# A change to a kernel

A Trainium2 kernel in Tile for eight cores. Each change is traced through the code before it is run; then its result is given, and at the end why.

## The inputs

From the reference program:

~~~python
kernel_name = 'mk_decoder_preln_d1_seqx_r8_06e241'
~~~

The reference program's inputs, by name, type and shape, before any split over the cores:

~~~text
x: bfloat16 [32, 64, 256]
ctx_1024: bfloat16 [32, 64, 128]
L0_attn_Wq: bfloat16 [256, 2048]
L0_attn_Wk: bfloat16 [256, 2048]
L0_attn_Wv: bfloat16 [256, 2048]
L0_attn_Ww: bfloat16 [256, 2048]
L0_attn_cq: bfloat16 [2048, 4]
L0_attn_ck: bfloat16 [2048, 4]
L0_attn_cv: bfloat16 [2048, 4]
L0_attn_Wf1: bfloat16 [256, 128]
L0_attn_Wf2: bfloat16 [128, 2048]
L0_attn_Wb: bfloat16 [256, 16]
L0_attn_Wg1: bfloat16 [256, 128]
L0_attn_Wg2: bfloat16 [128, 2048]
L0_attn_bg2: bfloat16 [2048]
L0_attn_norm_w: bfloat16 [128]
L0_attn_Wo: bfloat16 [2048, 256]
L0_xattn_Wq: bfloat16 [256, 2048]
L0_xattn_Wk: bfloat16 [128, 2048]
L0_xattn_Wv: bfloat16 [128, 2048]
L0_xattn_Wo: bfloat16 [2048, 256]
L0_xattn_gq: bfloat16 [128]
L0_xattn_gk: bfloat16 [128]
L0_ffn_gate_w: bfloat16 [8, 256]
L0_ffn_expert_w: bfloat16 [8, 256, 256]
L0_ffn_expert_b: bfloat16 [8, 256]
~~~

## The kernel

This version passes the check below.

~~~python
from contextlib import ExitStack
import ml_dtypes
import numpy as np
from concourse import mybir
import concourse.bass as bass
from concourse.kernels.custom_comms.mesh import tile_mesh_allgather_device
BF = mybir.dt.bfloat16
F16 = mybir.dt.float16
F32 = mybir.dt.float32
F32R = mybir.dt.float32r
U16 = mybir.dt.uint16
ACT = mybir.ActivationFunctionType
ALU = mybir.AluOpType
AX = mybir.AxisListType
CAP = 1.0e30
SCALE = 128 ** -0.5
def input_shard_spec():
    c = ("core_a", "core_b", "hbm")
    return {"x": (c, None, None), "ctx_1024": (c, None, None)}
def _consts():
    idx = np.arange(128)
    b, s = idx // 64, idx % 64
    ch = s // 32
    same = (b[:, None] == b[None, :]) & (ch[:, None] == ch[None, :])
    ident = np.eye(128)
    m1 = np.where(same, np.where(idx[:, None] <= idx[None, :], 0.5, -0.5), 0.0)
    rb, rh, rs = idx // 64, (idx % 64) // 32, idx % 32
    base = np.where(
        b[:, None] == rb[None, :],
        np.where(s[:, None] >= 32, -0.5, np.where(s[:, None] > rs[None, :], -1.0, 0.0)),
        0.0,
    )
    sel = (b[:, None] == rb[None, :]) & (s[:, None] == rs[None, :])
    mask1 = (same & (idx[:, None] <= idx[None, :])) * 1.0
    ch_, cb_ = idx // 64, (idx % 64) // 32
    mask2 = ((rh[:, None] == ch_[None, :]) & (rb[:, None] == cb_[None, :])) * 1.0
    a = (rh[None, :] == 0) * 1.0
    cat = np.concatenate(
        [ident, m1, base * a, base * (1 - a), sel * a, sel * (1 - a), np.ones((128, 128))], axis=1
    ).astype(ml_dtypes.bfloat16)
    f = np.concatenate([np.eye(128), mask1 * SCALE, mask2 * SCALE], axis=1).astype(np.float32)
    pm = np.concatenate([np.tile(mask1, (1, 4)), np.tile(mask2, (1, 2))], axis=1).astype(np.uint16)
    return cat, pm, f
def kernel(tc, ins, outs):
    nc = tc.nc
    V, S, G, T = nc.vector, nc.scalar, nc.gpsimd, nc.tensor
    out = outs[0]
    cat, pm, fc = _consts()
    cat_d = nc.inline_tensor(cat, name="kc_cat")
    pm_d = nc.inline_tensor(pm, name="kc_pm")
    fc_d = nc.inline_tensor(fc, name="kc_f")
    with ExitStack() as st:
        cp = st.enter_context(tc.tile_pool(name="const", bufs=1))
        wp = st.enter_context(tc.tile_pool(name="work", bufs=2))
        psA = st.enter_context(tc.tile_pool(name="psA", bufs=2, space=bass.MemoryType.PSUM))
        psB = st.enter_context(tc.tile_pool(name="psB", bufs=2, space=bass.MemoryType.PSUM))
        psC = st.enter_context(tc.tile_pool(name="psC", bufs=3, space=bass.MemoryType.PSUM))
        ps2 = st.enter_context(tc.tile_pool(name="ps2", bufs=1, space=bass.MemoryType.PSUM))
        def mkpt(pool, tag):
            def f(name, dt=F32):
                n = 512 if dt in (F32, F32R) else 1024
                return pool.tile([128, n], dt, tag=tag, name=name + tag)
            return f
        ptA, ptB, ptC = mkpt(psA, "A"), mkpt(psB, "B"), mkpt(psC, "C")
        pts = (ptA, ptB)
        def merge(*gens):
            gens = list(gens)
            while gens:
                for g in list(gens):
                    try:
                        next(g)
                    except StopIteration:
                        gens.remove(g)
                yield
        def run(*gens):
            gens = [list(g) if isinstance(g, tuple) else [g, 1] for g in gens]
            while gens:
                for g in list(gens):
                    for _ in range(g[1]):
                        try:
                            next(g[0])
                        except StopIteration:
                            gens.remove(g)
                            break
        def P(shape, dt, name, tag=None):
            return cp.tile(shape, dt, name=name, tag=tag or name)
        def W(shape, dt, name, tag=None):
            return wp.tile(shape, dt, name=name, tag=tag or name)
        def W3(shape, dt, name, tag=None):
            return wp.tile(shape, dt, name=name, tag=tag or name, bufs=2)
        def W4(shape, dt, name):
            return wp.tile(shape, dt, name=name, tag=name, bufs=3)
        last_ln = [None]
        last_T = {}
        def act(o, i, f, **kw):
            ins_ = S.activation(o, i, f, **kw)
            if f in (ACT.Exp, ACT.Tanh, ACT.Silu):
                tc.add_manual_dep(ins_.ins, last_ln[0].ins.name,
                                  mybir.DependencyInfo(mybir.DependencyClass.NoSync, mybir.DependencyReason.DATA), reason="table order")
            if f == ACT.Silu:
                last_ln[0] = ins_
            return ins_
        mhalf = P([128, 8], F32, "mhalf")
        G.memset(mhalf[:], -0.5)
        S.preload_act_table_set("softplus")
        xs = P([128, 2, 256], BF, "xs")
        nc.sync.dma_start(out=xs[:], in_=ins["x"][:, :, :].rearrange("b s d -> (b s) d").rearrange("(a p) d -> p a d", p=128))
        cst = P([128, 896], BF, "cst")
        nc.scalar.dma_start(out=cst[:], in_=cat_d[:, :])
        ident, m1, m2a, m2b, sela, selb, ones = [cst[:, i * 128:(i + 1) * 128] for i in range(7)]
        def ld2(key, n, name):
            t = P([128, 2, n], BF, name)
            nc.sync.dma_start(out=t[:], in_=ins[key][:, :].rearrange("(a p) n -> p a n", p=128))
            return t
        wf1 = ld2("L0_attn_Wf1", 128, "wf1")
        wf2 = W([128, 2048], BF, "wf2", "ex")
        nc.sync.dma_start(out=wf2[:], in_=ins["L0_attn_Wf2"][:, :])
        cr = W([16, 3, 512], BF, "cr", "E")
        for i, k in enumerate(("cv", "ck", "cq")):
            nc.scalar.dma_start(out=cr[:, i, :], in_=ins["L0_attn_" + k][:, :].rearrange("(h p) i -> h (p i)", p=128))
        br = P([16, 128], BF, "br")
        nc.scalar.dma_start(out=br[:], in_=ins["L0_attn_bg2"][:].rearrange("(h p) -> h p", p=128))
        wq = [{k: W([128, 2, 512], BF, "W" + k) for k in "wkqv"} for _ in range(4)]
        def loadW(r):
            for k in "wkqv":
                nc.sync.dma_start(out=wq[r][k][:], in_=ins["L0_attn_W" + k][:, r * 512:(r + 1) * 512].rearrange("(a p) n -> p a n", p=128))
        wg1 = ld2("L0_attn_Wg1", 128, "wg1")
        wb = ld2("L0_attn_Wb", 16, "wb")
        loadW(0)
        cx = P([128, 2, 128], BF, "cx")
        nc.sync.dma_start(out=cx[:], in_=ins["ctx_1024"][:, :, :].rearrange("b s d -> (b s) d").rearrange("(a p) d -> p a d", p=128))
        xwkv = P([128, 2, 2048], BF, "xwkv")
        nc.sync.dma_start(out=xwkv[:, 0], in_=ins["L0_xattn_Wk"][:, :])
        wg2 = [W([128, 512], BF, "wg2") for _ in range(4)]
        def loadg(r):
            nc.sync.dma_start(out=wg2[r][:], in_=ins["L0_attn_Wg2"][:, r * 512:(r + 1) * 512])
        loadg(0)
        fcs = P([128, 384], F32, "fcs")
        nc.sync.dma_start(out=fcs[:], in_=fc_d[:, :])
        eyef, mk1, mk2 = fcs[:, 0:128], fcs[:, 128:256], fcs[:, 256:384]
        vr = P([3, 128], BF, "vr")
        for i, k in enumerate(("L0_attn_norm_w", "L0_xattn_gq", "L0_xattn_gk")):
            nc.sync.dma_start(out=vr[i:i + 1, :], in_=ins[k][:].rearrange("(a p) -> a p", a=1))
        pmk = P([128, 768], U16, "pmk")
        nc.sync.dma_start(out=pmk[:], in_=pm_d[:, :])
        loadW(1)
        loadg(1)
        wo = P([128, 16, 256], BF, "wo")
        nc.sync.dma_start(out=wo[:], in_=ins["L0_attn_Wo"][:, :].rearrange("(h p) n -> p h n", p=128))
        xwk, xwv = xwkv[:, 0], xwkv[:, 1]
        xwq = [W([128, 2, 512], BF, "xwq", "W" + k) for k in "wkqv"]
        raw = P([128, 2, 16, 128], F16, "raw")
        l = P([128, 2, 2048], F16, "l")
        xwo = P([128, 16, 256], BF, "xwo", "l")
        eb = P([8, 256], BF, "eb")
        gw8 = P([8, 256], BF, "gw8")
        def late_loads(r):
            if r == 1:
                nc.sync.dma_start(out=xwkv[:, 1], in_=ins["L0_xattn_Wv"][:, :])
                nc.sync.dma_start(out=eb[:], in_=ins["L0_ffn_expert_b"][:, :])
                nc.sync.dma_start(out=gw8[:], in_=ins["L0_ffn_gate_w"][:, :])
            if r in (1, 2):
                loadW(r + 1)
                loadg(r + 1)
            if r == 3:
                for c in range(4):
                    nc.sync.dma_start(out=xwq[c][:], in_=ins["L0_xattn_Wq"][:, c * 512:(c + 1) * 512].rearrange("(a p) n -> p a n", p=128))
        one = P([128, 1], F32, "one")
        V.memset(one[:], 1.0)
        def layernorm(src, dst, a, tag):
            s6 = W([128, 6], F32, "s6" + tag)
            mv = W([128, 2], F32, "mv" + tag)
            V.bn_stats(s6[:], src)
            V.bn_aggr(mv[:], s6[:])
            V.tensor_scalar(mv[:, 1:2], mv[:, 1:2], 1e-5, None, op0=ALU.add)
            yield
            G.tensor_tensor(mv[:, 1:2], mv[:, 1:2], mhalf[:, 0:1], op=ALU.pow)
            V.tensor_scalar(dst, src, mv[:, 0:1], mv[:, 1:2], op0=ALU.subtract, op1=ALU.mult)
        def keep_warm(src, n):
            p = ptC("warm")
            for _ in range(n):
                T.matmul(p[:], id16[:], src, start=True, stop=True)
        def transpose_tok(hn, d, a):
            p = pts[a]("ptr", F16)
            for k in range(2):
                T.transpose(p[:, k * 128:(k + 1) * 128], hn[:, k * 128:(k + 1) * 128], id16[:])
            V.tensor_copy(d[:, :, a * 128:(a + 1) * 128], p[:, 0:256].rearrange("p (k t) -> p k t", k=2))
        id16 = P([128, 128], F16, "id16")
        V.tensor_copy(id16[:], ident)
        hT = P([128, 2, 256], F16, "hT")
        def ln1(a):
            hn = W([128, 256], F16, "hn")
            yield from layernorm(xs[:, a, :], hn[:], a, "1")
            transpose_tok(hn, hT, a)
        for _ in merge(ln1(0), ln1(1)):
            pass
        def rank1(w, name):
            p = ptC("pr" + name)
            for k in range(2):
                T.matmul(p[:, 0:256], w[:, k, :], hT[:, k, :], start=(k == 0), stop=(k == 1))
            d = P([128, 256], F16, name)
            V.tensor_copy(d[:], p[:, 0:256])
            return d
        f1T = rank1(wf1, "f1T")
        for c in range(4):
            for a in range(2):
                sl = slice(c * 512, (c + 1) * 512)
                p = pts[a]("pz")
                T.matmul(p[:], f1T[:, a * 128:(a + 1) * 128], wf2[:, sl], start=True, stop=True)
                last_ln[0] = S.activation(l[:, a, sl], p[:], ACT.Softplus, scale=-1.0)
        cw = {}
        for i, k in enumerate(("cv", "ck", "cq")):
            p = ptC("pcw", BF)
            v = cr[:, i, :].rearrange("h (p i) -> h i p", i=4)
            for j in range(4):
                T.transpose(p[:, j * 16:(j + 1) * 16], v[:, j, :], ident[0:16, 0:16])
            cw[k] = P([128, 16, 4], BF, "cw" + k)
            V.tensor_scalar(cw[k][:], p[:, 0:64].rearrange("p (i h) -> p h i", i=4), 0.5, None, op0=ALU.mult)
        pv_ = ptC("pvec", BF)
        T.transpose(pv_[:, 0:16], br[:], ident[0:16, 0:16])
        T.transpose(pv_[:, 16:19], vr[:], ident[0:3, 0:3])
        bgh = P([128, 16], F32, "bgh")
        V.tensor_scalar(bgh[:], pv_[:, 0:16], 0.5, None, op0=ALU.mult)
        nrm = P([128, 4], F32, "nrm")
        V.tensor_copy(nrm[:, 0:3], pv_[:, 16:19])
        V.tensor_scalar(nrm[:, 3:4], nrm[:, 1:2], nrm[:, 2:3], SCALE, op0=ALU.mult, op1=ALU.mult)
        nw, gqk = nrm[:, 0:1], nrm[:, 3:4]
        g1T = rank1(wg1, "g1T")
        pb = ptC("pb")
        for a in range(2):
            for k in range(2):
                T.matmul(pb[:, a * 16:(a + 1) * 16], hT[:, k, a * 128:(a + 1) * 128], wb[:, k, :], start=(k == 0), stop=(k == 1))
        beta = P([128, 2, 16], F32, "beta")
        bv = beta[:].rearrange("p a h -> p (a h)")
        act(bv, pb[:, 0:32], ACT.Tanh, scale=0.5)
        V.tensor_scalar(bv, bv, 0.5, 0.5, op0=ALU.mult, op1=ALU.add)
        pads = []
        for i in range(4):
            t = P([128, 2, 4, 68], F16, f"pad{i}")
            V.memset(t[:], 0.0)
            pads.append(t)
        npad = [0]
        c1 = P([128, 2, 16], F32, "c1")
        c1b = P([128, 2, 16], F16, "c1b")
        c2 = P([128, 2, 8], F32, "c2")
        rd = {}
        CW = {"w": "cv", "v": "cv", "q": "cq", "k": "ck"}
        def conv_round(r):
            qk = {k: W3([128, 4, 256], F16, "c" + k) for k in "wkqv"}
            gT = W3([128, 4, 256], F16, "gT")
            sub = {k: W3([128, 2, 4, 2, 32], F16, "sub" + k) for k in "wkv"}
            tk = {k: (W3([128, 4, 2, 128], F16, "t" + k), W3([128, 2, 2, 128], F16, "u" + k)) for k in "wv"}
            rd[r] = (qk, gT, sub, tk)
            hs = slice(r * 4, r * 4 + 4)
            rn = W([128, 2, 4], F32, "rn")
            diags = {}
            def mkdiag(hp, k):
                h0 = r * 4 + hp * 2
                d = diags[hp, k] = W([128, 8, 128], BF, "dg" + k)
                G.affine_select(
                    d[:], cw[k][:, h0:h0 + 2, :].rearrange("p h i -> p (h i)").unsqueeze(2).to_broadcast([128, 8, 128]),
                    pattern=[[0, 8], [-1, 128]], compare_op=ALU.is_equal, fill=0.0, base=0, channel_multiplier=1)
            def proj(hp, k):
                p = ptC("pp")
                for j in range(2):
                    for kk in range(2):
                        T.matmul(p[:, j * 256:(j + 1) * 256], wq[r][k][:, kk, (hp * 2 + j) * 128:(hp * 2 + j + 1) * 128], hT[:, kk, :],
                                 start=(kk == 0), stop=(kk == 1))
                pad = pads[npad[0] % 4]
                npad[0] += 1
                src = p[:].rearrange("p (j b t) -> p j b t", j=2, b=4)
                if r == 0 or k == "q":
                    V.tensor_copy(pad[:, :, :, 4:68], src)
                else:
                    S.activation(pad[:, :, :, 4:68], src, ACT.Copy)
                return pad
            def taps(hp, k, pad):
                pc = ptC("pc")
                for j in range(2):
                    for i in range(4):
                        T.matmul(pc[:, j * 256:(j + 1) * 256], diags[hp, CW[k]][:, j * 4 + i, :], pad[:, j, :, 1 + i:65 + i],
                                 start=(i == 0), stop=(i == 3))
                qv = qk[k][:, hp * 2:hp * 2 + 2, :].rearrange("p h t -> p (h t)")
                if r == 0:
                    act(qv, pc[:], ACT.Silu, scale=2.0)
                else:
                    th = W([128, 512], F32, "th")
                    act(th[:], pc[:], ACT.Tanh)
                    V.scalar_tensor_tensor(qv, th[:], 1.0, pc[:], op0=ALU.add, op1=ALU.mult)
                if k in sub:
                    G.tensor_copy(sub[k][:, hp], qk[k][:, hp * 2:hp * 2 + 2, :].rearrange("p j (b t) -> p b j t", b=4)[:, :, :, 0:32])
                if k in tk:
                    nc.sync.dma_start_transpose(tk[k][0][:, hp * 2:hp * 2 + 2].rearrange("p j a c -> p (j a) c"),
                                                qk[k][:, hp * 2:hp * 2 + 2, :].rearrange("p j t -> p (j t)"))
                    nc.sync.dma_start_transpose(tk[k][1][:, hp], sub[k][:, hp].rearrange("p b j t -> p (b j t)"))
            def ssq(hp):
                w2 = W([128, 2, 256], BF, "w2")
                V.tensor_tensor(w2[:], qk["w"][:, hp * 2:hp * 2 + 2, :], qk["w"][:, hp * 2:hp * 2 + 2, :], op=ALU.mult)
                pss = ptC("pss")
                for a in range(2):
                    for j in range(2):
                        c = a * 2 + j
                        T.matmul(pss[:, c:c + 1], w2[:, j, a * 128:(a + 1) * 128], ones[:, 0:1], start=True, stop=True)
                V.tensor_scalar(rn[:, :, hp * 2:hp * 2 + 2], pss[:, 0:4].rearrange("p (a j) -> p a j", a=2), 1e-6, None, op0=ALU.add)
            def gate(hp):
                p = ptC("pg")
                for j in range(2):
                    T.matmul(p[:, j * 256:(j + 1) * 256], wg2[r][:, (hp * 2 + j) * 128:(hp * 2 + j + 1) * 128], g1T[:], start=True, stop=True)
                for j in range(2):
                    h = r * 4 + hp * 2 + j
                    act(gT[:, hp * 2 + j, :], p[:, j * 256:(j + 1) * 256], ACT.Tanh, scale=0.5, bias=bgh[:, h:h + 1])
                gv = gT[:, hp * 2:hp * 2 + 2, :].rearrange("p h t -> p (h t)")
                G.tensor_scalar(gv, gv, 0.5, 0.5, op0=ALU.mult, op1=ALU.add)
            units = [(hp, k) for hp in range(2) for k in "wkqv"]
            prev = None
            for n, (hp, k) in enumerate(units):
                if k == "w":
                    for kk in ("cv", "ck", "cq"):
                        mkdiag(hp, kk)
                pad = proj(hp, k)
                if prev is not None:
                    taps(*prev)
                    if prev[1] == "k":
                        ssq(prev[0])
                prev = (hp, k, pad)
                if n == 1:
                    late_loads(r)
                yield
            taps(*prev)
            yield
            rv = rn[:].rearrange("p a h -> p (a h)")
            G.tensor_tensor(rv, rv, mhalf[:, 0:8], op=ALU.pow)
            G.tensor_tensor(c1[:, :, hs], rn[:], beta[:, :, hs], op=ALU.mult)
            G.tensor_copy(c1b[:, :, hs], c1[:, :, hs])
            gate(0)
            yield
            pc2 = ptC("pc2")
            cpair = c1b[:, :, hs].rearrange("p a (g j) -> p a g j", j=2)
            T.matmul(pc2[:, 0:4], sela, cpair[:, :, :, 0], start=True, stop=False)
            T.matmul(pc2[:, 0:4], selb, cpair[:, :, :, 1], start=False, stop=True)
            V.tensor_copy(c2[:, :, r * 2:r * 2 + 2], pc2[:, 0:4].rearrange("p (a g) -> p a g", a=2))
            gate(1)
            yield
        zp = []
        for i in range(2):
            a2 = P([128, 4, 128], F32R, f"a2m{i}")
            r2 = P([128, 4, 128], F16, f"r2m{i}")
            r1 = P([128, 4, 128], F16, f"r1m{i}")
            V.memset(a2[:].bitcast(F32), 0.0)
            V.memset(r2[:], 0.0)
            V.memset(r1[:], 0.0)
            zp.append((a2, r2, r1))
        mk2x = P([128, 4, 2, 32], F32, "mk2x")
        for g in range(2):
            V.tensor_copy(mk2x[:, 2 * g:2 * g + 2], mk2.rearrange("p (j b t) -> p j b t", j=2, b=2))
        acc1 = ps2.tile([128, 2, 256], F32, name="acc1", tag="acc")
        for a in range(2):
            T.matmul(acc1[:, a, :], ident, xs[:, a, :], start=(a == 0), stop=(a == 1), skip_group_check=True)
        nz = [0]
        def half2(ap):
            return ap.rearrange("p g (b t) -> p g b t", b=2)[:, :, :, 32:64]
        def attn_group(r, a):
            qk, gT, sub, tk = rd[r]
            pt = pts[a]
            h0 = r * 4
            hs = slice(h0, h0 + 4)
            sl = slice(h0 * 128, (h0 + 4) * 128)
            tok = slice(a * 128, (a + 1) * 128)
            a2m, r2m, r1m = zp[a]
            def pair0(k, g):
                return sub[k][:, g, 2 * a:2 * a + 2].rearrange("p b j t -> p (b j t)")
            lh = l[:, a, sl].rearrange("p (g j m) -> p g j m", g=2, j=2)
            px = pt("px")
            T.matmul(px[:], m1, l[:, a, sl], start=True, stop=True)
            px2 = pt("px2")
            T.matmul(px2[:, 0:256], m2a, lh[:, :, 0, :], start=True, stop=False)
            T.matmul(px2[:, 0:256], m2b, lh[:, :, 1, :], start=False, stop=True)
            yield
            for g in range(2):
                T.matmul(px2[:, 256 + g * 128:384 + g * 128], pair0("k", g), half2(qk["q"][:, 2 * g:2 * g + 2, tok]), start=True, stop=True,
                         skip_group_check=True)
            pA = pt("pA")
            for h in range(4):
                T.matmul(pA[:, h * 128:(h + 1) * 128], qk["k"][:, h, tok], qk["q"][:, h, tok], start=True, stop=True)
            A1 = W([128, 512], F32R, "A1")
            V.tensor_tensor(A1[:].rearrange("p (h t) -> p h t", h=4), pA[:].rearrange("p (h t) -> p h t", h=4),
                            mk1.unsqueeze(1).to_broadcast([128, 4, 128]), op=ALU.mult)
            V.tensor_tensor(half2(a2m[:]), px2[:, 256:512].rearrange("p (g b t) -> p g b t", g=4, b=2),
                            mk2x[:], op=ALU.mult)
            ex = W([128, 2, 512], F32, "ex")
            act(ex[:, 0, :], px[:], ACT.Exp)
            ex2 = W([128, 256], F32, "ex2")
            act(ex2[:], px2[:, 0:256], ACT.Exp)
            act(ex[:, 1, :], px[:], ACT.Exp, scale=-1.0)
            G.tensor_scalar(ex[:, 1, :], ex[:, 1, :], CAP, None, op0=ALU.min)
            yield
            E = W([128, 768], F32R, "E")
            V.tensor_scalar(ex[:, 0, :], ex[:, 0, :], CAP, None, op0=ALU.min)
            for h in range(4):
                V.scalar_tensor_tensor(E[:, h * 128:(h + 1) * 128], ex[:, 0, h * 128:(h + 1) * 128], c1[:, a, h0 + h:h0 + h + 1],
                                       tk["w"][0][:, h, a], op0=ALU.mult, op1=ALU.mult)
            for g in range(2):
                V.scalar_tensor_tensor(E[:, 512 + g * 128:640 + g * 128], ex2[:, g * 128:(g + 1) * 128], c2[:, a, r * 2 + g:r * 2 + g + 1],
                                       tk["w"][1][:, g, a], op0=ALU.mult, op1=ALU.mult)
            yield
            pS = pt("pS")
            for h in range(4):
                o = pS[:, h * 128:(h + 1) * 128]
                T.matmul(o, A1[:, h * 128:(h + 1) * 128], E[:, h * 128:(h + 1) * 128], start=True, stop=False)
                T.matmul(o, a2m[:, h, :], E[:, 512 + (h // 2) * 128:640 + (h // 2) * 128], start=False, stop=True)
            sc = W([128, 4, 128], F32, "sc")
            mx = W([128, 4], F32, "mx")
            for h in range(4):
                V.tensor_tensor_reduce(sc[:, h, :], ex[:, 1, h * 128:(h + 1) * 128], pS[:, h * 128:(h + 1) * 128], 1.0, -3.0e38,
                                       ALU.mult, ALU.max, mx[:, h:h + 1])
            yield
            V.tensor_scalar(mx[:], mx[:], -1.0, None, op0=ALU.mult)
            sm = W([128, 4], F32, "sm")
            aw = W([128, 4, 128], F16, "aw")
            for h in range(4):
                act(aw[:, h, :], sc[:, h, :], ACT.Exp, bias=mx[:, h:h + 1], accum_out=sm[:, h:h + 1])
            yield
            ET = W([128, 768], F32R, "ET")
            for lo, hi in ((0, 512), (512, 768)):
                pET = pt("pET")
                for c in range(lo, hi, 128):
                    T.transpose(pET[:, c - lo:c - lo + 128], E[:, c:c + 128].bitcast(F32), eyef)
                S.activation(ET[:, lo:hi], pET[:, 0:hi - lo], ACT.Copy)
            yield
            Pt = W([128, 512], F32R, "Pt")
            V.tensor_tensor(Pt[:], ex[:, 1, :], aw[:].rearrange("p h t -> p (h t)"), op=ALU.mult)
            pPT = pt("pPT")
            for h in range(4):
                T.transpose(pPT[:, h * 128:(h + 1) * 128], Pt[:, h * 128:(h + 1) * 128].bitcast(F32), eyef)
            PT = W([128, 4, 128], F32R, "PT")
            S.activation(PT[:].rearrange("p h t -> p (h t)"), pPT[:], ACT.Copy)
            yield
            pR = pt("pR")
            for h in range(4):
                T.matmul(pR[:, h * 128:(h + 1) * 128], ET[:, h * 128:(h + 1) * 128], PT[:, h, :], start=True, stop=True)
            pR2 = pt("pR2")
            for g in range(2):
                T.matmul(pR2[:, g * 128:(g + 1) * 128], ET[:, 512 + g * 128:640 + g * 128], half2(PT[:, 2 * g:2 * g + 2, :]), start=True, stop=True)
            V.copy_predicated(r1m[:].rearrange("p h t -> p (h t)"), pmk[:, 0:512], pR[:])
            V.tensor_tensor(half2(r2m[:]), pR2[:, 0:256].rearrange("p (g b t) -> p g b t", g=4, b=2),
                            pmk[:, 512:768].rearrange("p (g b t) -> p g b t", g=4, b=2), op=ALU.mult)
            yield
            pO = pt("pO")
            for h in range(4):
                o = pO[:, h * 128:(h + 1) * 128]
                T.matmul(o, r1m[:, h, :], tk["v"][0][:, h, a], start=True, stop=False)
                T.matmul(o, r2m[:, h, :], tk["v"][1][:, h // 2, a], start=False, stop=True)
            ss = W([128, 8], F32, "ss")
            for h in range(4):
                S.activation(W([128, 128], BF, "sqj")[:], pO[:, h * 128:(h + 1) * 128], ACT.Square, accum_out=ss[:, h:h + 1])
            yield
            G.tensor_tensor(ss[:, 4:8], sm[:], sm[:], op=ALU.mult)
            G.tensor_scalar(ss[:, 4:8], ss[:, 4:8], 1e-5, None, op0=ALU.mult)
            V.scalar_tensor_tensor(ss[:, 0:4], ss[:, 0:4], 1.0 / 128, ss[:, 4:8], op0=ALU.mult, op1=ALU.add)
            G.tensor_tensor(ss[:, 0:4], ss[:, 0:4], mhalf[:, 0:4], op=ALU.pow)
            og = W([128, 4, 128], F16, "og")
            V.tensor_tensor(og[:], pO[:].rearrange("p (h d) -> p h d", h=4), ss[:, 0:4].unsqueeze(2).to_broadcast([128, 4, 128]), op=ALU.mult)
            yield
            pOT = pt("pOT", F16)
            for h in range(4):
                T.transpose(pOT[:, h * 128:(h + 1) * 128], og[:, h, :], id16[:])
            oT = last_T["o"] = W([128, 4, 128], F16, "oT")
            V.scalar_tensor_tensor(oT[:], pOT[:, 0:512].rearrange("p (h t) -> p h t", h=4), nw, gT[:, :, tok], op0=ALU.mult, op1=ALU.mult)
            for h in range(4):
                T.matmul(acc1[:, a, :], oT[:, h, :], wo[:, h0 + h, :], start=False, stop=(r == 3 and h == 3),
                         skip_group_check=True)
        kx = P([128, 16, 256], F16, "kx")
        vT = P([128, 16, 256], F16, "vT", "vx")
        cT = P([128, 256], BF, "cT")
        kr = P([128, 2, 16], F32, "kr")
        def key_sums():
            pcx = ptB("pcx", BF)
            for a in range(2):
                T.transpose(pcx[:, a * 128:(a + 1) * 128], cx[:, a, :], ident)
            V.tensor_copy(cT[:], pcx[:, 0:256])
            for c in range(4):
                for a in range(2):
                    p = ptB("pkx")
                    T.matmul(p[:], cT[:, a * 128:(a + 1) * 128], xwk[:, c * 512:(c + 1) * 512], start=True, stop=True)
                    S.activation(raw[:, a, c * 4:c * 4 + 4].rearrange("p h d -> p (h d)"), p[:], ACT.Copy)
                    for h in range(c * 4, c * 4 + 4):
                        V.tensor_tensor_reduce(W([128, 128], BF, "kj")[:], raw[:, a, h], raw[:, a, h], 1.0 / 128, 1e-5, ALU.mult, ALU.add, kr[:, a, h:h + 1])
                    if c % 2:
                        krs = kr[:, a, (c - 1) * 4:(c + 1) * 4]
                        G.tensor_tensor(krs, krs, mhalf[:, 0:8], op=ALU.pow)
                    yield
        def keys():
            for c in range(4):
                for a in range(2):
                    kn = raw[:, a, c * 4:c * 4 + 4]
                    V.tensor_tensor(kn, kn, kr[:, a, c * 4:c * 4 + 4].unsqueeze(2).to_broadcast([128, 4, 128]), op=ALU.mult)
                    pk = ptC("pkT", F16)
                    for h in range(4):
                        T.transpose(pk[:, h * 128:(h + 1) * 128], kn[:, h, :], id16[:])
                    S.activation(kx[:, c * 4:c * 4 + 4, a * 128:(a + 1) * 128], pk[:, 0:512].rearrange("p (h t) -> p h t", h=4), ACT.Copy, scale=gqk)
                    if a:
                        yield
        gwT = P([128, 2, 8], F32, "gwT")
        def values():
            pgw = ptC("pgw", BF)
            for k in range(2):
                T.transpose(pgw[:, k * 8:(k + 1) * 8], gw8[:, k * 128:(k + 1) * 128], ident[0:8, 0:8])
            V.tensor_copy(gwT[:].rearrange("p k e -> p (k e)"), pgw[:, 0:16])
            for h in range(0, 16, 2):
                p = ptC("pvT")
                for j in range(2):
                    T.matmul(p[:, j * 256:(j + 1) * 256], xwv[:, (h + j) * 128:(h + j + 1) * 128], cT[:], start=True, stop=True)
                S.activation(vT[:, h:h + 2, :].rearrange("p h s -> p (h s)"), p[:], ACT.Copy)
                if h % 4:
                    yield
        vw = []
        def value_out():
            nc.sync.dma_start(out=xwo[:], in_=ins["L0_xattn_Wo"][:, :].rearrange("(h p) n -> p h n", p=128))
            tags = ["dgcv", "dgck", "dgcq"] * 2 + ["Wk", "Wv"]
            for half in range(2):
                for b in range(4):
                    t = W([128, 4, 256], F16, "vw", tags[half * 4 + b])
                    vw.append(t)
                    for g in range(0, 4, 2):
                        p = ptC("pvw")
                        for i in range(2):
                            for j in range(2):
                                h = (half * 4 + g + i) * 2 + j
                                T.matmul(p[64 * j:64 * j + 64, i * 256:(i + 1) * 256], vT[:, h, b * 64:(b + 1) * 64], xwo[:, h, :], start=True, stop=True)
                        o = t[:, g:g + 2, :].rearrange("p g n -> p (g n)")
                        if g:
                            V.tensor_copy(o, p[:])
                        else:
                            S.activation(o, p[:], ACT.Copy)
                    if b % 2:
                        yield
        ew = P([128, 8, 2, 256], BF, "ew", "xwkv")
        def load_late():
            nc.sync.dma_start(out=ew[:], in_=ins["L0_ffn_expert_w"][:, :, :].rearrange("e (a p) n -> p e a n", p=128))
            yield
        h2T = [P([128, 2, 128], F16, f"h2T{a}") for a in range(2)]
        qx = [None, None]
        rq = P([128, 2, 16], F32, "rq")
        def ln2(a):
            hn2 = W([128, 256], F16, "hn2", "hn")
            yield from layernorm(acc1[:, a, :], hn2[:], a, "2")
            p = pts[a]("ptr2", F16)
            for k in range(2):
                T.transpose(p[:, k * 128:(k + 1) * 128], hn2[:, k * 128:(k + 1) * 128], id16[:])
            V.tensor_copy(h2T[a][:], p[:, 0:256].rearrange("p (k t) -> p k t", k=2))
            yield
        def qx_half(hh, a):
            h0 = hh * 8
            q2s = []
            for hq in range(2):
                p = ptC("pqx")
                for j in range(4):
                    h = h0 + hq * 4 + j
                    for k in range(2):
                        T.matmul(p[:, j * 128:(j + 1) * 128], xwq[h // 4][:, k, (h % 4) * 128:(h % 4) * 128 + 128], h2T[a][:, k, :], start=(k == 0), stop=(k == 1))
                qv = qx[a][:, h0 + hq * 4:h0 + hq * 4 + 4, :]
                S.activation(qv.rearrange("p h t -> p (h t)"), p[:], ACT.Copy)
                q2 = W([128, 4, 128], BF, "q2", "sq")
                if hh:
                    S.activation(q2[:].rearrange("p h t -> p (h t)"), p[:], ACT.Square)
                else:
                    V.tensor_tensor(q2[:], qv, qv, op=ALU.mult)
                q2s.append(q2)
                yield
            pq1 = pts[a]("pq1")
            for c in range(8):
                T.matmul(pq1[:, c:c + 1], q2s[c // 4][:, c % 4, :], ones[:, 0:1], start=True, stop=True)
            rqs = rq[:, a, h0:h0 + 8]
            V.tensor_scalar(rqs, pq1[:, 0:8], 1.0 / 128, 1e-5, op0=ALU.mult, op1=ALU.add)
            G.tensor_tensor(rqs, rqs, mhalf[:, 0:8], op=ALU.pow)
            yield
        def xunit(hh, a):
            h0 = hh * 8
            pt = pts[a] if hh == 0 else ptC
            p = pt("psx")
            for b in range(2):
                for h in range(8):
                    T.matmul(p[64 * b:64 * b + 64, h * 64:(h + 1) * 64], qx[a][:, h0 + h, b * 64:b * 64 + 64],
                             kx[:, h0 + h, (2 * a + b) * 64:(2 * a + b) * 64 + 64], start=True, stop=True)
            pv3 = p[:].rearrange("p (h s) -> p h s", h=8)
            mx = W4([128, 8], F32, "mxx")
            V.tensor_reduce(mx[:], pv3, axis=AX.X, op=ALU.max)
            yield
            rqs = rq[:, a, h0:h0 + 8]
            ax = W3([128, 8, 64], F16, "ax", "ck")
            sm = W4([128, 8], F32, "smx")
            if hh == 0 or a == 0:
                s3 = W3([128, 8, 64], F32, "s3", "cw")
                V.tensor_tensor(s3[:], pv3, mx[:].unsqueeze(2).to_broadcast([128, 8, 64]), op=ALU.subtract)
                V.tensor_tensor(s3[:], s3[:], rqs.unsqueeze(2).to_broadcast([128, 8, 64]), op=ALU.mult)
                act(ax[:], s3[:], ACT.Exp)
                yield
                V.tensor_reduce(sm[:], ax[:], axis=AX.X, op=ALU.add)
            else:
                G.tensor_tensor(mx[:], mx[:], rqs, op=ALU.mult)
                G.tensor_scalar(mx[:], mx[:], -1.0, None, op0=ALU.mult)
                for h in range(8):
                    act(ax[:, h, :], pv3[:, h, :], ACT.Exp, scale=rqs[:, h:h + 1], bias=mx[:, h:h + 1], accum_out=sm[:, h:h + 1])
                yield
            V.reciprocal(sm[:], sm[:])
            V.tensor_tensor(ax[:], ax[:], sm[:].unsqueeze(2).to_broadcast([128, 8, 64]), op=ALU.mult)
            yield
            pT = pt("pxT", F16)
            for g in range(4):
                T.transpose(pT[:, g * 128:(g + 1) * 128], ax[:, 2 * g:2 * g + 2, :].rearrange("p h s -> p (h s)"), id16[:])
            aT = W3([128, 4, 128], F16, "aT", "cq")
            V.tensor_copy(aT[:].rearrange("p g t -> p (g t)"), pT[:, 0:512])
            last_T["x"] = aT
            yield from until("vw")
            yield
            for g in range(4):
                for b in range(2):
                    T.matmul(acc1[64 * b:64 * b + 64, a, :], aT[:, g, b * 64:(b + 1) * 64], vw[hh * 4 + 2 * a + b][:, g, :], start=False, stop=(hh == 1 and g == 3),
                             skip_group_check=True)
        def chain(*gens):
            for g in gens:
                yield from g
        def until(*keys):
            while not done.issuperset(keys):
                yield
        def mark(key, gen, later=0):
            while True:
                if later:
                    with tc.high_priority(offset=-later):
                        more = next(gen, done)
                else:
                    more = next(gen, done)
                if more is done:
                    break
                yield
            done.add(key)
        done = set()
        def xstream(a):
            qx[a] = W([128, 16, 128], F16, "qx", "ex")
            yield from ln2(a)
            yield from qx_half(0, a)
            yield from until("keys")
            yield from merge(xunit(0, a), chain(qx_half(1, a), xunit(1, a)))
        h3T = P([128, 2, 2, 128], F16, "h3T")
        fin = [P([128, 256], BF, "fin%d" % a) for a in range(2)]
        def ffn(a):
            pt = pts[a]
            h3 = W([128, 256], F32, "h3", "A1")
            yield from layernorm(acc1[:, a, :], h3[:], a, "3")
            yield
            p = pt("p3")
            for k in range(2):
                T.transpose(p[:, k * 128:(k + 1) * 128], h3[:, k * 128:(k + 1) * 128], eyef)
            h3f = W([128, 2, 128], F32, "h3f", "PT")
            V.tensor_copy(h3f[:].rearrange("p k t -> p (k t)"), p[:, 0:256])
            S.activation(h3T[:, a].rearrange("p k t -> p (k t)"), p[:, 0:256], ACT.Copy)
            pl = pt("pl")[:, 0:8]
            for k in range(2):
                T.matmul(pl, h3f[:, k, :], gwT[:, k, :], start=(k == 0), stop=(k == 1))
            pys_ = []
            def py():
                pys = (pt if len(pys_) == 3 or (a and len(pys_) == 1) else ptC)("py")
                e2 = len(pys_)
                for k in range(2):
                    T.matmul(pys[:], h3T[:, a, k, :], ew[:, 2 * e2:2 * e2 + 2, k, :], start=(k == 0), stop=(k == 1))
                pys_.append(pys)
            if a == 0:
                yield
                yield
            py()
            py()
            for e2 in range(4):
                yield
                if e2 and e2 < 3:
                    py()
                pys = pys_[e2]
                if e2 == 0:
                    m8 = W([128, 8], F32, "m8")
                    V.max(m8[:], pl)
                    hm = W([128, 1], F32, "hm")
                    V.tensor_scalar(hm[:], m8[:, 0:1], m8[:, 1:2], -0.5, op0=ALU.add, op1=ALU.mult)
                    tg = W([128, 8], F32, "tg")
                    act(tg[:], pl, ACT.Tanh, bias=hm[:])
                    gt = W([128, 8], F32, "gt")
                    V.tensor_scalar(gt[:], pl, m8[:, 1:2], 0.5, op0=ALU.is_ge, op1=ALU.mult)
                    V.scalar_tensor_tensor(gt[:], tg[:], 1.0, gt[:], op0=ALU.add, op1=ALU.mult)
                for j in range(2):
                    e = e2 * 2 + j
                    ye = wp.tile([128, 256], F16, name="ye", tag="ye", bufs=4)
                    if (e2 + a) % 2:
                        V.tensor_scalar(ye[:], pys[:, j * 256:(j + 1) * 256], gt[:, e:e + 1], None, op0=ALU.mult)
                    else:
                        S.activation(ye[:], pys[:, j * 256:(j + 1) * 256], ACT.Copy, scale=gt[:, e:e + 1])
                    T.matmul(acc1[:, a, :], id16[:], ye[:], start=False, stop=False, skip_group_check=True)
                if e2 == 1:
                    pgt = pt("pgt")[:, 0:128]
                    T.transpose(pgt[0:8, :], gt[:], eyef)
                    gtT = W([8, 128], F16, "gtT")
                    V.tensor_copy(gtT[:], pgt[0:8, :])
                    T.matmul(acc1[:, a, :], gtT[:], eb[:], start=False, stop=False, skip_group_check=True)
            yield
            S.activation(fin[a][:], acc1[:, a, :], ACT.Copy)
        run(conv_round(0), mark("sums", key_sums(), 100))
        def stream(a):
            for r in range(4):
                yield from until(*(["conv%d" % r] if r else []))
                yield from attn_group(r, a)
            done.add(("attn", a))
            yield from until(("attn", 0), ("attn", 1))
            if a:
                keep_warm(last_T["o"][:].rearrange("p h t -> p (h t)"), 5)
            yield from xstream(a)
            done.add(("x", a))
            yield from until(("x", 0), ("x", 1))
            if a:
                keep_warm(last_T["x"][:].rearrange("p h t -> p (h t)"), 5)
            yield from ffn(a)
        run(stream(0), stream(1),
            chain(*[mark("conv%d" % r, conv_round(r)) for r in range(1, 4)], mark("keys", keys(), 150), mark("values", values(), 150), load_late(), mark("vw", value_out(), 150)))
        of = out[:, :, :].rearrange("b s d -> (b s) d").rearrange("(r a p) d -> a p r d", a=2, p=128)
        for a in (1, 0):
            every = P([128, 8, 256], BF, "every%d" % a, ("kx", "vx")[a])
            tile_mesh_allgather_device(tc, every[:], fin[a][:], "R p f -> S p R f", replica_groups=[list(range(8))], stream="gather%d" % a)
            nc.sync.dma_start(out=of[a], in_=every[:])
~~~

## The check

Each version is built for the chip and then run in the instruction-level simulator with its race detector on. The run must end, and the outputs must be finite and agree with the reference within bounds. A version can fail by a data race, a semaphore race, a deadlock, NaN or inf, wrong values, a read of memory that it has not written, or a refusal by the build. The simulator fills memory that was never written with NaN and refuses most reads of bytes that still belong to an earlier tile. Tile gives a tile its slot at its first write; tiles of one tag take their slots in the order in which the code first writes them, while other ready work may be reordered; a deadlock over slots is found when the kernel is built. The race detector takes semaphore waits and drains, with what follows from them, as order. Queue order serves between TensorE's matmuls and transposes, except in the row-tile case below; on another engine it does not order a compute instruction's write after an earlier compute instruction's read, whatever the distance. It also counts as data races, when nothing orders them, two engines on one PSUM bank and 32-partition quadrant, reads included; two matmuls from different row tiles of one tiling mode into one bank and quadrant; and two Pool instructions in which different Q7 cores both read or both write the same 16 partitions, the cores being counted from each operand's start partition. A wait on an engine's compute instruction covers its earlier compute instructions. Most reads of SBUF or PSUM bytes last written under another tensor's name are refused, padding included.

## Change 1, to the kernel above

~~~diff
--- before.py
+++ after.py
@@ -129,8 +129,9 @@
         loadW(0)
         cx = P([128, 2, 128], BF, "cx")
         nc.sync.dma_start(out=cx[:], in_=ins["ctx_1024"][:, :, :].rearrange("b s d -> (b s) d").rearrange("(a p) d -> p a d", p=128))
-        xwkv = P([128, 2, 2048], BF, "xwkv")
-        nc.sync.dma_start(out=xwkv[:, 0], in_=ins["L0_xattn_Wk"][:, :])
+        xwk = P([128, 2048], BF, "xwk")
+        xwv = P([128, 2048], BF, "xwv")
+        nc.sync.dma_start(out=xwk[:], in_=ins["L0_xattn_Wk"][:, :])
         wg2 = [W([128, 512], BF, "wg2") for _ in range(4)]
         def loadg(r):
             nc.sync.dma_start(out=wg2[r][:], in_=ins["L0_attn_Wg2"][:, r * 512:(r + 1) * 512])
@@ -147,16 +148,17 @@
         loadg(1)
         wo = P([128, 16, 256], BF, "wo")
         nc.sync.dma_start(out=wo[:], in_=ins["L0_attn_Wo"][:, :].rearrange("(h p) n -> p h n", p=128))
-        xwk, xwv = xwkv[:, 0], xwkv[:, 1]
+        nc.sync.dma_start(out=xwv[:], in_=ins["L0_xattn_Wv"][:, :])
         xwq = [W([128, 2, 512], BF, "xwq", "W" + k) for k in "wkqv"]
         raw = P([128, 2, 16, 128], F16, "raw")
         l = P([128, 2, 2048], F16, "l")
-        xwo = P([128, 16, 256], BF, "xwo", "l")
+        xwo = [P([128, 8, 256], BF, "xwo%d" % i, ("xwk", None)[i]) for i in range(2)]
         eb = P([8, 256], BF, "eb")
         gw8 = P([8, 256], BF, "gw8")
         def late_loads(r):
             if r == 1:
-                nc.sync.dma_start(out=xwkv[:, 1], in_=ins["L0_xattn_Wv"][:, :])
+                for i in range(2):
+                    nc.sync.dma_start(out=xwo[i][:], in_=ins["L0_xattn_Wo"][i * 1024:(i + 1) * 1024, :].rearrange("(h p) n -> p h n", p=128))
                 nc.sync.dma_start(out=eb[:], in_=ins["L0_ffn_expert_b"][:, :])
                 nc.sync.dma_start(out=gw8[:], in_=ins["L0_ffn_gate_w"][:, :])
             if r in (1, 2):
@@ -502,10 +504,6 @@
                         yield
         gwT = P([128, 2, 8], F32, "gwT")
         def values():
-            pgw = ptC("pgw", BF)
-            for k in range(2):
-                T.transpose(pgw[:, k * 8:(k + 1) * 8], gw8[:, k * 128:(k + 1) * 128], ident[0:8, 0:8])
-            V.tensor_copy(gwT[:].rearrange("p k e -> p (k e)"), pgw[:, 0:16])
             for h in range(0, 16, 2):
                 p = ptC("pvT")
                 for j in range(2):
@@ -515,7 +513,10 @@
                     yield
         vw = []
         def value_out():
-            nc.sync.dma_start(out=xwo[:], in_=ins["L0_xattn_Wo"][:, :].rearrange("(h p) n -> p h n", p=128))
+            pgw = ptC("pgw", BF)
+            for k in range(2):
+                T.transpose(pgw[:, k * 8:(k + 1) * 8], gw8[:, k * 128:(k + 1) * 128], ident[0:8, 0:8])
+            V.tensor_copy(gwT[:].rearrange("p k e -> p (k e)"), pgw[:, 0:16])
             tags = ["dgcv", "dgck", "dgcq"] * 2 + ["Wk", "Wv"]
             for half in range(2):
                 for b in range(4):
@@ -526,7 +527,7 @@
                         for i in range(2):
                             for j in range(2):
                                 h = (half * 4 + g + i) * 2 + j
-                                T.matmul(p[64 * j:64 * j + 64, i * 256:(i + 1) * 256], vT[:, h, b * 64:(b + 1) * 64], xwo[:, h, :], start=True, stop=True)
+                                T.matmul(p[64 * j:64 * j + 64, i * 256:(i + 1) * 256], vT[:, h, b * 64:(b + 1) * 64], xwo[h // 8][:, h % 8, :], start=True, stop=True)
                         o = t[:, g:g + 2, :].rearrange("p g n -> p (g n)")
                         if g:
                             V.tensor_copy(o, p[:])
@@ -534,7 +535,7 @@
                             S.activation(o, p[:], ACT.Copy)
                     if b % 2:
                         yield
-        ew = P([128, 8, 2, 256], BF, "ew", "xwkv")
+        ew = P([128, 8, 2, 256], BF, "ew", "l")
         def load_late():
             nc.sync.dma_start(out=ew[:], in_=ins["L0_ffn_expert_w"][:, :, :].rearrange("e (a p) n -> p e a n", p=128))
             yield
@@ -716,7 +717,8 @@
                 keep_warm(last_T["x"][:].rearrange("p h t -> p (h t)"), 5)
             yield from ffn(a)
         run(stream(0), stream(1),
-            chain(*[mark("conv%d" % r, conv_round(r)) for r in range(1, 4)], mark("keys", keys(), 150), mark("values", values(), 150), load_late(), mark("vw", value_out(), 150)))
+            chain(merge(mark("conv1", conv_round(1)), mark("values", values(), 100)), mark("conv2", conv_round(2)), mark("conv3", conv_round(3)),
+                  mark("keys", keys(), 150), mark("vw", value_out(), 150), load_late()))
         of = out[:, :, :].rearrange("b s d -> (b s) d").rearrange("(r a p) d -> a p r d", a=2, p=128)
         for a in (1, 0):
             every = P([128, 8, 256], BF, "every%d" % a, ("kx", "vx")[a])
~~~

### Trace

1. The hunks, in order.
 - Hunk 1: `xwkv` (8192 bytes a partition) becomes `xwk` and `xwv`, 4096 bytes each under their own tags. Wk is loaded into `xwk`.
 - Hunk 2: Wv is loaded at the start, after `wo`. `xwo` becomes two tiles `[128, 8, 256]`: `xwo0` under tag `xwk`, `xwo1` under its own tag. `late_loads(1)` loads both instead of Wv.
 - Hunk 3: the transposes of `gw8` into `pgw`, and the copy to `gwT`, leave `values`.
 - Hunk 4: they enter `value_out`, and the Wo load leaves it.
 - Hunk 5: the index becomes `xwo[h // 8][:, h % 8, :]`.
 - Hunk 6: `ew` moves from tag `xwkv` to tag `l`.
 - Hunk 7: `values` is merged with `conv1`; `load_late` moves to the end of the chain.

2. Names. `P(..., ("xwk", None)[i])` with `tag or name` gives tag `xwk` for i = 0 and `xwo1` for i = 1. No use of `xwkv` is left: the late load and the tag of `ew` were the remaining ones. `xwk[:, c * 512:(c + 1) * 512]` and `xwv[:, (h + j) * 128:...]` index tiles directly, with the same columns as before.

3. Space. Growth is `xwo1`, 4096 bytes. The total is near the limit, so it is added up per partition, each tile rounded to 32 bytes.
 - Const: the loads `mhalf` to `cx` with `wf1`, `br`, `wg1`, `wb` come to 4704; `xwk`, `xwv`, `xwo1` 12288; `fcs`, `vr`, `pmk` 3328; `wo`, `raw`, `l` 24576; `eb`, `gw8` 1024.
 - Const, rest: `one`, `id16`, `hT`, `f1T`, `g1T` 2336; `cw*`, `bgh`, `nrm`, `beta` 608; pads 4352; `c1`, `c1b`, `c2` 256; `zp` 8192; `mk2x` 1024; `kx`, `vx` 16384; `cT`, `kr`, `gwT`, `h2T`, `rq`, `h3T`, `fin` 3904. Const is 82976.
 - Work: `ex` 8192, `E` 6144, `W*` 16384, `wg2` 2048, layernorm 384, `hn` 1024, `c*` 16384, `gT` 4096, `sub*` 6144, `t*` 8192, `u*` 4096, `rn` 64, `dg*` 12288, `th` 4096, `w2` 2048.
 - Work, rest: `A1` 4096, `ex2` 2048, `sc` 4096, `mx` and `sm` 128, `aw` 2048, `ET` 6144, `Pt` and `PT` 8192, `sq` and `sqj` 2560, `ss` 64, `og` and `oT` 4096, `kj` 512, `mxx` and `smx` 192, the gate tiles 256, `ye` 2048, `gtT` 512. Work is 128576.
 - Together 211552. The Trainium skill's SBUF page puts the usable space at about 208 KiB, which is 212992. The margin is about 1,200 bytes. The gather's body is left out; nothing printed allocates more. It fits, narrowly.

4. Does `xwo0` overwrite Wk that is still to be read? The readers of `xwk` are the `pkx` matmuls of `key_sums`, all traced in the first `run(conv_round(0), mark("sums", ...))`. The write of `xwo0` is traced in `late_loads(1)`, at n = 1 of `conv_round(1)`, in the second `run`. The slot is given at that write, after the release of `xwk` behind those matmuls. Could this close a cycle? `loadW(2)` stands behind it on the sync queue, but `key_sums` needs `cx`, `xwk`, the B banks, `raw` and `kr` among others, and nothing that it needs comes from a later sync load. No cycle forms.

5. Contents of `xwo`. Tile i holds rows i·1024 to i·1024 + 1023, viewed `(h p) n -> p h n`, so 8 heads each. In `value_out`, `h = (half * 4 + g + i) * 2 + j` starts at 0, is 7 at half 0, g 2, i 1, j 1, then 8 at half 1, and ends at 15. Hence half 0 reads tile 0 and half 1 reads tile 1, at h % 8. This matches head h of the old tile. Both loads are traced in `conv1`, long before `vw`.

6. Early `values`: do its inputs exist? It reads `xwv`, written by the DMA after `wo`, and `cT`, written in `key_sums` in the earlier run. `vT` is the first tile of tag `vx`; `every0` comes only after the run. With h = 0, 2, ..., 14 it yields after h = 2, 6, 10 and 14, so two `pvT` banks are used per step beside the tiles of `conv1`.

7. Could psC, with its three slots, lock up? `pvT` is written by two matmuls and read by one `S.activation`, and depends on nothing in `conv1` apart from a slot. Conversely, a `pp` or `pc` behind it waits only for that copy. A `pp` held across its pad copy releases without needing any `pvT`. Lower priority delays the matmuls but adds no edge. No cycle.

8. The `gw8` transposes. Had they stayed in `values`, the first merged sweep would have read `gw8` before `late_loads(1)` at n = 1. They are now in `value_out`, after `conv3`. `gwT` is read in `ffn`, reached only after `xunit` passes `until("vw")`, so the copy is traced first. The output `pgw` is bf16 like the input, as a transpose requires.

9. Does `ew` take the slot of `l` too early in trace order? Rounds of the second `run` are counted. `conv_round` yields 11 times (8 units, then 3). The merge yields on sweeps 1 to 11, and once more on sweep 12, where `conv1` ends and is marked. `conv2` yields in rounds 13 to 23, and `conv3` in 24 to 34. Round 35 marks `conv3`, and `keys` yields in 35 to 38. `vw` yields in 39 to 42. In round 43 it is marked, and `load_late` writes `ew` in the same call.

10. The streams: `attn_group` yields 10 times. Group 0 ends in round 11, group 1 starts in round 13, group 2 in round 25, group 3 in round 36, for both a. `l` is read only before the first yield of each group, so its last reads are traced in round 36, seven rounds before `ew`. The DMA waits for the release behind those matmuls.

11. `ew` before its readers: `mark` adds `vw` and the chain goes straight on to `load_late` without a yield, so the DMA is traced before any stream can pass `until("vw")`, and thus before `py()`. Closed.

12. The shift by one round for the double-buffered tiles of `conv_round`: `conv2` starts in round 13, after group 0 ended in round 11; `conv3` starts in round 24, after group 1 ended in round 23. The third tile of each tag is thus written after the last traced read of the first. The `wq` and `wg2` loads keep their order. The `vw` tiles on `dg*`, `Wk`, `Wv` are still written after `late_loads(3)`.

13. Engines and banks: no instruction is of a new kind. The column-tiled `vw` matmuls write different quadrants from j = 0 and j = 1, with both full K. The DMAs land in SBUF, and semaphores are all generated by dependency. No hand-made wait was removed with the moved blocks.

14. Weighing. No fault was met. The riskiest new access is the load of `xwo0` over `xwk`, closed by `key_sums` being traced whole in the earlier `run`; next is `ew` over `l`, closed by round 36 against 43. The residual doubt is the roughly 1,200 bytes of space. The forecast is a pass.

Verdict before the run: it passes the check (chance of passing: 82 in 100).

### Result

The version passed the check.

## Why change 1 passed

A near version produced NaN or inf:

~~~text
concourse.bass_interp.WorkerFailure: Worker process crashed during simulation: 1 (exit code 1), 2 (exit code 1), 3 (exit code 1), 4 (exit code 1), 5 (exit code 1), 6 (exit code 1), 7 (exit code 1), 8 (exit code 1)
Worker 1 raised bass_rust.NonfiniteError: pgwC_663 has 2048 nan elements, 100%
(The other workers' errors are in this exception's `raised`, and on stderr.)
~~~

From that version to this one:

~~~diff
--- before.py
+++ after.py
@@ -505,8 +505,4 @@
         gwT = P([128, 2, 8], F32, "gwT")
         def values():
-            pgw = ptC("pgw", BF)
-            for k in range(2):
-                T.transpose(pgw[:, k * 8:(k + 1) * 8], gw8[:, k * 128:(k + 1) * 128], ident[0:8, 0:8])
-            V.tensor_copy(gwT[:].rearrange("p k e -> p (k e)"), pgw[:, 0:16])
             for h in range(0, 16, 2):
                 p = ptC("pvT")
@@ -518,4 +514,8 @@
         vw = []
         def value_out():
+            pgw = ptC("pgw", BF)
+            for k in range(2):
+                T.transpose(pgw[:, k * 8:(k + 1) * 8], gw8[:, k * 128:(k + 1) * 128], ident[0:8, 0:8])
+            V.tensor_copy(gwT[:].rearrange("p k e -> p (k e)"), pgw[:, 0:16])
             tags = ["dgcv", "dgck", "dgcq"] * 2 + ["Wk", "Wv"]
             for half in range(2):
~~~

The delicate point is where the moved `pgw` block falls in trace order. `gw8` is loaded in `late_loads(1)`, which `conv_round(1)` calls at `if n == 1`, its second step. Change 1 puts `values` beside that round: `merge(mark("conv1", conv_round(1)), mark("values", values(), 100))`. The first sweep therefore runs `conv_round(1)` only to its first yield, then the opening of `values`.

In the near version that opening held `T.transpose(pgw[:, k * 8:(k + 1) * 8], gw8[...], ident[0:8, 0:8])`. It was traced one sweep before the DMA into `gw8`, so no dependency on the load existed and the transposes read never-written bytes. The message fits: `pgwC_663 has 2048 nan elements, 100%`, and 128 partitions by the 16 columns written are 2048.

The rule comes from the code and the check: Tile orders a read only after writes already traced, and the simulator fills unwritten memory with NaN. In this version the `pgw` block opens `value_out`, chained after `conv3` and `keys`, well after the load. The other inputs of `values` are already written: `xwv` by a DMA traced at the start, `cT` in `key_sums`. `gwT` is still written in time, because `ffn` follows `yield from until("vw")`. The slot reuses hold too: `xwo0` follows all of `key_sums`, and `ew` follows the last traced read of `l`.

On a chip. No chip run of this version is shown, and a pass in the simulator leaves that open.

The trace in hindsight. Step 8 decided it: "the first merged sweep would have read `gw8` before `late_loads(1)`" is what the near version's run showed. Steps 4, 9 and 10 close the slot reuses; recounted, the last reads of `l` fall in round 36 and `ew` in round 43.

Step 2 is false where it says "the late load and the tag of `ew` were the remaining ones": there was also `xwk, xwv = xwkv[:, 0], xwkv[:, 1]`, likewise deleted, so its conclusion stands. Step 6 names `every0` as the tile that follows `vT` on tag `vx`; by `("kx", "vx")[a]` it is `every1`, while `every0` takes `kx`. Both are made after the run, so that conclusion stands too.

Step 3 recounts to 211552 bytes against about 208 KiB, but rested on the gather's body, which is left out. The result settles that the build found space, and that no slot deadlock arises in step 7.

To carry over. When a generator is moved earlier or merged with another, compare the first step in which it reads each loaded tile with the step in which that load is traced; a read traced before its load has no dependency on it.
